# A change to a kernel

A Trainium2 kernel in raw Bass. Each change is traced through the code before it is run; then its result is given, and at the end why.

## The inputs

From the reference program:

~~~python
kernel_name = 'mk_vit_tower_d1_tok_img256_r4_a5154c'
~~~

The reference program's inputs, by name, type and shape:

~~~text
x: float32 [16, 1, 224, 224]
L0_tok_pe_w: float32 [64, 1, 4, 4]
L0_tok_pe_b: float32 [64]
L0_tok_pe_ng: float32 [64]
L0_tok_pe_nb: float32 [64]
L0_tok_n1g: float32 [2, 64]
L0_tok_n1b: float32 [2, 64]
L0_tok_qkv_w: float32 [2, 192, 64]
L0_tok_qkv_b: float32 [2, 192]
L0_tok_rpb: float32 [2, 169, 8]
L0_tok_proj_w: float32 [2, 64, 64]
L0_tok_proj_b: float32 [2, 64]
L0_tok_n2g: float32 [2, 64]
L0_tok_n2b: float32 [2, 64]
L0_tok_w1: float32 [2, 256, 64]
L0_tok_b1: float32 [2, 256]
L0_tok_w2: float32 [2, 64, 256]
L0_tok_b2: float32 [2, 64]
L0_attn_W_fused: float32 [195, 64]
L0_attn_W0: float32 [64, 256]
L0_attn_W1: float32 [256, 64]
L0_attn_P0: float32 [64, 256]
L0_attn_P1: float32 [256, 64]
L0_ffn_gate_w: float32 [64, 8]
L0_ffn_gate_b: float32 [8]
L0_ffn_w1: float32 [8, 64, 256]
L0_ffn_b1: float32 [8, 256]
L0_ffn_w2: float32 [8, 256, 64]
L0_ffn_b2: float32 [8, 64]
~~~

## The kernel

This version passes the check below. Parts that the changes do not touch are left out, as marked.

~~~python
from contextlib import ExitStack
import concourse.bass as bass
from concourse import mybir
F32 = mybir.dt.float32
I32 = mybir.dt.int32
ALU = mybir.AluOpType
ACT = mybir.ActivationFunctionType
AX = mybir.AxisListType
B = 16
C = 64
WS = 7
NW = 8
N = WS * WS
SIDE = NW * WS
NH = 8
# ... lines 16 to 18 left out
PAIRS = NW // 2
HALF = 64
P = 128
GROUPS = B * NW
UNCUT = B * (NW - 1)
# ... lines 24 to 28 left out
T = SIDE * SIDE
CH = 16
# ... lines 31 to 37 left out
TILES = 4
SIZE = TILES * P
SETS = TOKENS // SIZE
# ... lines 41 to 46 left out
class Steps:
    def __init__(self, sem, per):
        self.sem, self.per, self.base, self.n = sem, per, 0, 0
    def start(self, group):
        self.base, self.n = group * self.per, 0
# ... lines 52 to 54 left out
    def wait(self, engine):
        engine.wait_ge(self.sem, self.base + self.n)
    def end(self):
        assert self.n == self.per, (self.n, self.per)
# ... lines 59 to 68 stand in the diff
def settle(engine):
    engine.nop(nofuse=True)
def ones_row(ap):
    return ap[C:C + 1]
def tokens(ap, half):
    return ap.rearrange("(p w) t c -> w t p c", w=2)[half]
def swin_block(nc, k, V, src, dst):
    with ExitStack() as ctx:
        def sb(name, shape, dt=F32):
            return ctx.enter_context(nc.sbuf_tensor(f"{name}_{k}", shape, dt))
        def sem(name):
            return ctx.enter_context(nc.semaphore(f"{name}_{k}"))
        banks = [ctx.enter_context(nc.psum_tensor(f"bank{i}_{k}", [P, 512], F32)) for i in range(8)]
        ps_a, ps_pt1, ps_c, ps_d, ps_s0, ps_s1, ps_pt0, ps_o = banks
# ... lines 83 to 95 left out
        head_mask = sb("head_mask", [C, NH])
        masks = sb("masks", [HALF + N, 3, N])
# ... lines 98 to 100 left out
        patches = sb("patches", [PIX + 1, 2, NW, HALF]) if k == 0 else None
        xa = sb("xa", [P, 2, PAIRS, C])
        xr = sb("xr", [P, 2, PAIRS, C])
        xt = sb("xt", [P, 512])
# ... lines 105 to 110 stand in the diff
        row_max = sb("row_max", [P, 2, NH])
# ... lines 112 to 118 stand in the diff
        norms = {}
        for name in ("pe", "ln1", "ln2"):
            norms[name] = dict(
                xc=sb(f"{name}_xc", [P, PAIRS, C]), sq=sb(f"{name}_sq", [P, PAIRS, C]),
                xn=sb(f"{name}_xn", [P, PAIRS, C]), s=sb(f"{name}_s", [P, PAIRS]),
                m=sb(f"{name}_m", [P, PAIRS]), ss=sb(f"{name}_ss", [P, PAIRS]),
                var=sb(f"{name}_var", [P, PAIRS]), rstd=sb(f"{name}_rstd", [P, PAIRS]),
                chain=Steps(sem(f"{name}_chain"), 9 if name == "pe" else 7), rstd_ready=sem(f"{name}_rstd"))
# ... lines 127 to 129 left out
        prep_act = sem("prep_act")
        row_moved = sem("row_moved")
        x_in = [sem("x_in0"), sem("x_in1")]
        xp_psum = sem("xp_psum")
        xr_ready, xt_psum, xt_ready = sem("xr_ready"), sem("xt_psum"), sem("xt_ready")
        qk_psum, qk_ready, v_psum = sem("qk_psum"), sem("qk_ready"), sem("v_psum")
        v_ready, k_ready = sem("v_ready"), sem("k_ready")
        s_psum, max_ready, shifted, exp_ready = sem("s_psum"), sem("max_ready"), sem("shifted"), sem("exp_ready")
        p_psum, pt_ready, pv_done = sem("p_psum"), sem("pt_ready"), sem("pv_done")
        rec_ready, oa_ready, ot_psum, ot_ready = sem("rec_ready"), sem("oa_ready"), sem("ot_psum"), sem("ot_ready")
        proj_psum, x1_ready, t2_psum, xt2_ready = sem("proj_psum"), sem("x1_ready"), sem("t2_psum"), sem("xt2_ready")
        h_psum, h_ready, y_psum, out_ready = sem("h_psum"), sem("h_ready"), sem("y_psum"), sem("out_ready")
# ... lines 142 to 167 stand in the diff
            def _(sp):
                def load(out, in_):
                    sp.dma_start(out, in_).then_inc(loaded, 16)
# ... lines 171 to 184 left out
                if k == 0:
# ... lines 186 to 188 left out
                    sp.dma_start(pe_shift[:, :], V["pe_nb"].rearrange("(a c) -> a c", a=1).broadcast_to([P, C])).then_inc(loaded, 16)
                sp.wait_ge(prep_act, 1)
# ... lines 191 to 199 left out
                if k == 1:
                    sp.dma_start(masks[HALF:HALF + N, :, :], V["masks"].rearrange("m q k -> q m k")).then_inc(bias_set, 16)
# ... lines 202 to 205 left out
            def _(pool):
# ... lines 207 to 209 left out
                nc.gpsimd.memset(head_mask[:, :], 1.0).then_inc(prep_pe, 1)
# ... lines 211 to 213 left out
                nc.gpsimd.affine_select(out=head_mask[:, :], in_=head_mask[:, :], compare_op=ALU.is_ge, fill=0.0,
                                        base=0, pattern=[[-HD, NH]], channel_multiplier=1).then_inc(prep_pe, 1)
                pool.wait_ge(prep_pe, 6)
                nc.gpsimd.affine_select(out=head_mask[:, :], in_=head_mask[:, :], compare_op=ALU.is_ge, fill=0.0,
                                        base=HD - 1, pattern=[[HD, NH]], channel_multiplier=-1).then_inc(prep_pe, 1)
                q2 = q_rows[HALF:P, :, :, :].rearrange("p u w q -> p (u w) q")
                nc.gpsimd.affine_select(out=q2, in_=q2, compare_op=ALU.not_equal, fill=1.0, base=-(N - 1),
                                        pattern=[[0, 2 * NW], [1, HALF]], channel_multiplier=1).then_inc(prep_pe, 1)
            @block.vector
            def _(dve):
                for t in (w_qkv, w_proj, w_up):
# ... lines 225 to 230 stand in the diff
                nc.vector.memset(xa[:, :, :, :], 0.0)
                for t in (xt, ot, xt2):
                    nc.vector.memset(t[C:P, :], 1.0)
# ... lines 234 to 239 left out
                else:
                    nc.vector.memset(masks[0:HALF, :, :], 0.0).then_inc(prep, 1)
# ... lines 242 to 244 left out
                nc.vector.memset(v_blk[HALF:P, :, :, :, HV + HD:HV + HD + 1], 1.0)
                dve.wait_ge(loaded, 16 * (16 if k == 0 else 12))
                dve.wait_ge(pe_fold, 1)
                nc.vector.tensor_tensor(folded[:, 0:3 * C], ps_a[0:1, 0:3 * C], bias_in[:, 0:3 * C], ALU.add).then_inc(prep, 1)
                nc.vector.tensor_tensor(folded[:, 3 * C:], ps_c[0:1, 0:F], bias_in[:, 3 * C:], ALU.add).then_inc(prep, 1)
                nc.vector.tensor_scalar(w_qkv[0:C, :], w_qkv[0:C, :], norm_g[:, 0:1], None, ALU.mult).then_inc(prep, 1)
                nc.vector.tensor_scalar(w_up[0:C, :], w_up[0:C, :], norm_g[:, 1:2], None, ALU.mult).then_inc(prep, 1)
                dve.wait_ge(prep, 8)
# ... lines 253 to 268 stand in the diff
            c.wait(eng)
            c.did(nc.vector.tensor_tensor(T["xc"][:, :, :], x, T["m"][:, :].unsqueeze(2).broadcast_to([P, PAIRS, C]), ALU.subtract))
            c.wait(eng)
            c.did(nc.vector.tensor_tensor(T["sq"][:, :, :], T["xc"][:, :, :], T["xc"][:, :, :], ALU.mult))
            c.wait(eng)
# ... lines 274 to 286 stand in the diff
            T = norms[name]
            eng.wait_ge(T["chain"].sem, g * T["chain"].per + 6)
            nc.gpsimd.tensor_tensor(T["rstd"][:, :], T["var"][:, :], neghalf[:, :], ALU.pow).then_inc(T["rstd_ready"], 1)
        PE_N, LN_N = norms["pe"]["chain"].per, 7
        def x_present(eng, group):
            if k == 0:
# ... lines 293 to 298 stand in the diff
                after(sp, xp_psum, g - 1)
                sp.dma_start(patches[0:PIX, u, :, 0:N],
                             src[:, bass.ds(g, 1), :, :].rearrange("x g w t -> x (g w) t")).then_inc(x_in[u], 16)
            else:
                after(sp, norms["ln1"]["chain"].sem, (g - 2) * LN_N + LN_N)
                settle(sp)
                after(sp, xr_ready, g - 1)
                for half in range(2):
                    sp.dma_start(xa[HALF * half:HALF * half + N, u, :, :],
                                 tokens(src[bass.ds(g, 1)].rearrange("g w t c -> (g w) t c"), half)).then_inc(x_in[u], 16)
        def sync_store(sp, group):
            g, u = group.g, group.odd
            sp.wait_ge(out_ready, g + 1)
            for half in range(2):
                sp.dma_start(tokens(dst[bass.ds(g, 1)].rearrange("g w t c -> (g w) t c"), half),
                             xo[HALF * half:HALF * half + N, u, :, :]).then_inc(stored[u], 16)
# ... lines 315 to 321 stand in the diff
            i.then_inc(xp_psum, 1)
        def pe_transpose(pe, out, x):
            settle(pe)
            for p in range(PAIRS):
                i = nc.tensor.transpose(out[0:C, p * P:(p + 1) * P], x[:, p, :], ident[:, :])
            return i
        def pe_xt(pe, group):
# ... lines 329 to 334 stand in the diff
            nc.tensor.matmul(ps_a[:, :], w_qkv[:, 0:2 * C], xt[:, :], start=True, stop=True).then_inc(qk_psum, 1)
        def pe_v(pe, group):
            pe.wait_ge(qk_ready, group.g * 2 + 2)
            for p in range(PAIRS):
                i = nc.tensor.matmul(ps_a[:, p * C:(p + 1) * C], xt[:, p * P:(p + 1) * P], w_qkv[:, 2 * C:3 * C],
                                     start=True, stop=True)
            i.then_inc(v_psum, 1)
        def pe_scores(pe, group, p):
            g, u = group.g, group.odd
            if p == 0:
                pe.wait_ge(qk_ready, g * 2 + 2)
                pe.wait_ge(k_ready, g + 1)
            after(pe, shifted, g * 4 + (p - 1))
            for half in range(2):
# ... lines 349 to 355 stand in the diff
            g = group.g
            pe.wait_ge(exp_ready, g * 4 + (p + 1))
            after(pe, pt_ready, g * 4 + (p - 1))
            for hp in range(NH // 2):
                i = nc.tensor.transpose(ps_pt[p % 2][:, hp * P:(hp + 1) * P],
                                        probs[:, p % 2, 2 * hp:2 * hp + 2, :].rearrange("p a b -> p (a b)"), ident[:, :])
            i.then_inc(p_psum, 1)
        def pe_pv(pe, group, p):
            g, u = group.g, group.odd
            pe.wait_ge(pt_ready, g * 4 + (p + 1))
            if p == 0:
                pe.wait_ge(v_ready, g + 1)
                after(pe, oa_ready, g)
            for half in range(2):
                for hp in range(NH // 2):
                    at = (p * 4 + hp) * 2 * HV
                    i = nc.tensor.matmul(ps_o[HALF * half:HALF * half + HALF, at:at + 2 * HV],
                                         probs_t[:, p % 2, hp, HALF * half:HALF * half + HALF],
                                         v_blk[:, u, 2 * p + half, hp, :], start=True, stop=True)
            i.then_inc(pv_done, 1)
# ... lines 376 to 396 stand in the diff
            pe.wait_ge(h_ready, group.g * 2 + 2)
            for p in range(PAIRS):
                out = ps_c[:, p * C:(p + 1) * C]
                for f in range(2):
                    nc.tensor.matmul(out, hid[:, f, p * P:(p + 1) * P], w_down[:, f, :], start=(f == 0), stop=False)
                i = nc.tensor.matmul(out, ones1[:, :], b_down[:, :], start=False, stop=True)
            i.then_inc(y_psum, 1)
        def act_xt(act, group):
            g = group.g
            act.wait_ge(xt_psum, g + 1)
            after(act, v_psum, g)
            nc.scalar.copy(xt[0:C, :], ps_a[0:C, :]).then_inc(xt_ready, 1)
        def act_qk(act, group):
            g, u = group.g, group.odd
            act.wait_ge(qk_psum, g + 1)
            after(act, s_psum, g * 4 - 4)
            nc.scalar.copy(q_rows[0:C, u, :, :].rearrange("p w q -> p (w q)"), ps_a[0:C, :]).then_inc(qk_ready, 1)
            after(act, k_ready, g)
            nc.scalar.copy(kt[:, :], ps_a[C:2 * C, :]).then_inc(qk_ready, 1)
        def act_exp(act, group, p):
            act.wait_ge(shifted, group.g * 4 + (p + 1))
            nc.scalar.activation(probs[:, p % 2, :, 0:N], probs[:, p % 2, :, 0:N], ACT.Exp).then_inc(exp_ready, 1)
        def act_pt(act, group, p):
            g = group.g
            act.wait_ge(p_psum, g * 4 + (p + 1))
            after(act, pv_done, g * 4 + (p - 1))
            nc.scalar.copy(probs_t[:, p % 2, :, :].rearrange("p a b -> p (a b)"), ps_pt[p % 2][:, :]).then_inc(pt_ready, 1)
        def act_ot(act, group):
# ... lines 425 to 451 stand in the diff
            s = ps_s[p % 2][:, 0:KEYS].rearrange("p (h n) -> p h n", h=NH)
            nc.vector.tensor_reduce(row_max[:, p % 2, :], s, AX.X, ALU.max).then_inc(max_ready, 1)
            after(dve, p_psum, g * 4 + (p - 1))
            dve.wait_ge(max_ready, g * 4 + (p + 1))
            nc.vector.tensor_tensor(probs[:, p % 2, :, 0:N], s, row_max[:, p % 2, :].unsqueeze(2).broadcast_to([P, NH, N]),
                                    ALU.subtract).then_inc(shifted, 1)
        def dve_v(dve, group):
# ... lines 459 to 463 left out
            for half in range(2):
                rows = v[HALF * half:HALF * half + HALF]
                nc.vector.tensor_copy(blk[0:HALF, half, :, :, 0:HD], rows[:, :, 0:NH:2, :])
                i = nc.vector.tensor_copy(blk[HALF:P, half, :, :, HV:HV + HD], rows[:, :, 1:NH:2, :])
            i.then_inc(v_ready, 1)
        def dve_oa(dve, group):
            g = group.g
            dve.wait_ge(pv_done, g * 4 + 4)
            o = ps_o[:, 0:PAIRS * NH * HV].rearrange("p (a v) -> p a v", v=HV)
            nc.vector.reciprocal(rec[:, :].unsqueeze(2), o[:, :, HD:HV]).then_inc(rec_ready, 1)
            dve.wait_ge(rec_ready, g + 1)
            after(dve, ot_psum, g)
# ... lines 476 to 494 stand in the diff
            after(pool, x1_ready, group.g - 1)
            settle(pool)
            nc.gpsimd.tensor_copy(xr[:, group.odd, :, :], xa[:, group.odd, :, :]).then_inc(xr_ready, 1)
        def pool_keys(pool, group):
            g, u = group.g, group.odd
            pool.wait_ge(qk_ready, g * 2 + 2)
            after(pool, s_psum, g * 4 - 4)
# ... lines 502 to 670 stand in the diff
            return ctx.enter_context(nc.sbuf_tensor("f_" + name, shape, dt))
        def sem(name):
            return ctx.enter_context(nc.semaphore("f_" + name))
# ... lines 674 to 688 left out
        xn = sb("xn", [P, 2, C])
# ... lines 690 to 692 left out
        rows = sb("rows", [P, CH, QKV3])
# ... lines 694 to 716 left out
        with nc.Block() as block:
            @block.sync
            def _(sp):
                sp.dma_start(w_f[:, :], V["w_fused_t"]).then_inc(loaded, 16)
                for j, (a, b) in enumerate((("W0_t", "P0_t"), ("W1", "P1"))):
                    for t, n in ((st[2 * j], a), (wp[:, j], b)):
                        src = V[n].rearrange("(s f) c -> s (f c)", s=FS).unsqueeze(0).broadcast_to([B, FS, FI * C])
                        sp.dma_start(t[:, :, :].rearrange("p f c -> p (f c)") , src).then_inc(loaded, 16)
            @block.gpsimd
            def _(pool):
# ... lines 727 to 740 left out
            def _(dve):
                nc.vector.memset(m0[:, :, :], 0.0)
                nc.vector.memset(m1[:, :, :], 0.0)
                nc.vector.memset(flag[:, :], 1).then_inc(flag_ready, 1)
                dve.wait_ge(loaded, 16 * 5)
                nc.vector.tensor_tensor(s0[:, :, :], s0[:, :, :], wp[:, 0], ALU.add)
                nc.vector.tensor_tensor(s1[:, :, :], s1[:, :, :], wp[:, 1], ALU.add)
        def chunks(eng, chunk, skipped=None):
# ... lines 749 to 763 left out
        with nc.Block() as block:
            @block.sync
            def _(sp):
                def chunk(sp, i):
# ... lines 768 to 775 left out
                    sp.dma_start(rows[:, :, :].rearrange("p t c -> p (t c)"),
                                 scratch.rearrange("b t c -> b (t c)").unsqueeze(1).broadcast_to([B, FS, CH * QKV3])).then_inc(rows_in, 16)
                    sp.dma_start(res[:, :, :].rearrange("p t c -> p (t c)"),
                                 x[:, bass.ds(at, CH), :].rearrange("b t c -> b (t c)").unsqueeze(1).broadcast_to([B, FS, CH * C])).then_inc(rows_in, 16)
# ... lines 780 to 786 left out
            def _(pe):
                def chunk(pe, i):
                    pe.wait_ge(pre.sem, i * pre.per + 7)
                    settle(pe)
                    for j in range(2):
                        nc.tensor.transpose(ps_t[0:C, j * P:(j + 1) * P], xn[:, j, :], ident[:, :]).then_inc(xt_psum, 1)
# ... lines 793 to 796 left out
                    with pe.Fori(0, CH) as t:
                        n = i * CH + t
                        pe.wait_ge(per_step.sem, n * per_step.per + 4)
                        for j, e in enumerate(eights(prod_b)):
                            last = nc.tensor.matmul(ps_pred[:, :], same_image[:, :], e, start=(j == 0), stop=(j == 3))
                        last.then_inc(pred_psum, 1)
                        pe.wait_ge(g_ready, n + 1)
                        for j, e in enumerate(eights(prod_g)):
                            last = nc.tensor.matmul(ps_out[:, :], same_image[:, :], e, start=(j == 0), stop=(j == 3))
                        last.then_inc(out_psum, 1)
# ... lines 807 to 810 left out
            def _(act):
                def chunk(act, i):
                    act.wait_ge(xt_psum, i * 2 + 2)
                    nc.scalar.copy(xnt[:, :], ps_t[0:C, 0:2 * P]).then_inc(xt_ready, 1)
# ... lines 815 to 820 left out
                    with act.Fori(0, CH // 2) as t2:
                        for u in range(2):
# ... lines 823 to 825 left out
                            nc.scalar.copy(now[:, u, :], rows[:, bass.ds(t, 1), :].rearrange("p t c -> p (t c)")).then_inc(now_ready, 1)
# ... lines 827 to 832 left out
            def _(dve):
                tt, ts, red = nc.vector.tensor_tensor, nc.vector.tensor_scalar, nc.vector.tensor_reduce
                def norms(c, i):
# ... lines 836 to 870 left out
                def one(c, n, t, u):
# ... lines 872 to 943 left out
            def _(pool):
                def chunk(pool, i):
# ... lines 946 to 949 left out
                    with pool.Fori(0, CH // 2) as t2:
                        for u in range(2):
# ... lines 952 to 956 left out
                            nc.gpsimd.tensor_scalar(om[:, :], sig[:, :], -1.0, 1.0, ALU.mult, ALU.add).then_inc(pool_ds, 1)
# ... lines 958 to 968 left out
def experts(nc, V, x, out):
    with ExitStack() as ctx:
        def sb(name, shape, dt=F32):
            return ctx.enter_context(nc.sbuf_tensor("e_" + name, shape, dt))
        def sem(name):
            return ctx.enter_context(nc.semaphore("e_" + name))
        banks = [ctx.enter_context(nc.psum_tensor(f"e_bank{i}", [P, 512], F32)) for i in range(8)]
# ... lines 976 to 991 left out
        xr = sb("xr", [P, 2, TILES, C])
        xc, sq, xn = sb("xc", [P, TILES, C]), sb("sq", [P, TILES, C]), sb("xn", [P, TILES, C])
        s, m, ss, var, rstd = [sb(n, [P, TILES]) for n in ("s", "m", "ss", "var", "rstd")]
        xt = sb("xt", [P, 2, SIZE])
        top, low, first, total, share, pos, kept = [sb(n, [P, TILES]) for n in
                                                    ("top", "low", "first", "total", "share", "pos", "kept")]
        z, ez, eq, choice, place = [sb(n, [P, TILES, E]) for n in ("z", "ez", "eq", "choice", "place")]
        before = sb("before", [P, TILES + 1, E])
# ... lines 1000 to 1005 left out
        x_in, stored = [sem("x_in0"), sem("x_in1")], [sem("stored0"), sem("stored1")]
        ln = Steps(sem("ln"), 7)
        pick = Steps(sem("pick"), 17)
        end = Steps(sem("end"), 7)
        rstd_ready, xt_psum, xt_ready, logit_psum, ez_ready = [sem(n) for n in (
            "rstd_ready", "xt_psum", "xt_ready", "logit_psum", "ez_ready")]
        choice_psum, count_psum, choice_ready = sem("choice_psum"), sem("count_psum"), sem("choice_ready")
        xr_ready = sem("xr_ready")
# ... lines 1014 to 1016 left out
        with nc.Block() as block:
            @block.sync
            def _(sp):
# ... lines 1020 to 1030 left out
            def _(pool):
# ... lines 1032 to 1048 left out
            def _(dve):
                nc.vector.memset(w1[C:P, :, :], 0.0).then_inc(zeroed, 1)
                dve.wait_ge(zeroed, 1)
                nc.vector.memset(w1[C:C + E, :, :], OFF).then_inc(zeroed, 1)
                nc.vector.memset(b2[:, :], 0.0).then_inc(zeroed, 1)
                nc.vector.memset(xt[C:P, :, :], 1.0)
                for e in range(E):
                    nc.vector.memset(rank[:, :, e:e + 1], float(E - e))
# ... lines 1057 to 1062 left out
        def sync_load(sp, group):
            u = group.odd
            after(sp, ln.sem, (group.g - 2) * ln.per + ln.per)
            settle(sp)
            after(sp, xr_ready, group.g - 1)
            settle(sp)
            sp.dma_start(xg[:, u, :, :], tiles(x_t, group.g)).then_inc(x_in[u], 16)
        def sync_store(sp, group):
            u = group.odd
            sp.wait_ge(end.sem, group.g * end.per + end.per)
            settle(sp)
            sp.dma_start(tiles(out_t, group.g), res[:, u, :, :]).then_inc(stored[u], 16)
        def pe_xt(pe, group):
            pe.wait_ge(ln.sem, group.g * ln.per + ln.per)
            settle(pe)
            for t in range(TILES):
                i = nc.tensor.transpose(ps_t[0:C, t * P:(t + 1) * P], xn[:, t, :], ident[:, :])
            i.then_inc(xt_psum, 1)
# ... lines 1081 to 1099 left out
        def pe_hidden(pe, group, n):
            g, u = group.g, group.odd
            e, half = n // 2, n % 2
# ... lines 1103 to 1114 left out
        def pe_out(pe, group, n):
            g, u = group.g, group.odd
            e, half = n // 2, n % 2
# ... lines 1118 to 1135 left out
        def act_xt(act, group):
            act.wait_ge(xt_psum, group.g + 1)
            after(act, hid_used, group.g * UNITS - UNITS)
            nc.scalar.copy(xt[0:C, group.odd, :], ps_t[0:C, :]).then_inc(xt_ready, 1)
        def act_exp(act, group):
            act.wait_ge(pick.sem, group.g * pick.per + 2)
            nc.scalar.activation(ez[:, :, :], z[:, :, :], ACT.Exp).then_inc(ez_ready, 1)
# ... lines 1143 to 1232 left out
        def steps(eng, step, a_only, c_only):
# ... lines 1234 to 1239 left out
            last = Group(SETS // 2 - 1, 1)
            step(eng, last, False, True)
            c_only(eng, last)
        with nc.Block() as block:
            @block.sync
            def _(sp):
                def step(sp, group, a, c):
                    if a:
                        sync_load(sp, group.next())
                    if c:
                        sync_store(sp, group.prev())
# ... lines 1251 to 1254 left out
            def _(pe):
                def a_only(pe, group):
                    pe_xt(pe, group)
                    pe_logits(pe, group)
                    pe_choice(pe, group)
                def step(pe, group, a, c):
# ... lines 1261 to 1274 left out
            def _(act):
                def a_only(act, group):
                    act_xt(act, group)
                    act_exp(act, group)
                    act_choice(act, group)
                def step(act, group, a, c):
# ... lines 1281 to 1290 left out
            def _(dve):
                def a_only(dve, group):
                    dve_norm(dve, group)
                    dve_choose(dve, group)
                    dve_count(dve, group)
                def step(dve, group, a, c):
# ... lines 1297 to 1308 left out
            def _(pool):
                steps(pool, lambda pool, group, a, c: pool_rstd(pool, group.next()) if a else None,
                      pool_rstd, lambda pool, group: None)
def shift_windows(nc, src, dst):
# ... lines 1313 to 1317 left out
    last = NW - 1
# ... lines 1319 to 1322 left out
        for rows, old_rows, down in ((slice(0, KEEP), slice(SHIFT, WS), 0), (slice(KEEP, WS), slice(0, SHIFT), 1)):
# ... lines 1324 to 1334 left out
def unshift_windows(nc, src, dst):
# ... lines 1336 to 1339 left out
    last = NW - 1
# ... lines 1341 to 1350 left out
        for rows, at in ((slice(0, KEEP), slice(SIDE - KEEP, SIDE)), (slice(KEEP, WS), slice(0, SHIFT))):
# ... lines 1352 to 1356 left out
def move_images(nc, name, image):
    with nc.semaphore(name + "_0") as s0, nc.semaphore(name + "_1") as s1, nc.Block() as block:
        def half(eng, sem, first):
# ... lines 1360 to 1365 left out
        def _(sp):
            half(sp, s0, 0)
        @block.scalar
        def _(act):
            half(act, s1, B // 2)
def vit_tower(nc, V, out):
    def dram(name, shape):
        return nc.dram_tensor(name, shape, F32, kind="Internal").ap()
    windows = [GROUPS, NW, N, C]
    first, shifted, second = dram("first", windows), dram("shifted_in", windows), dram("second", windows)
# ... lines 1376 to 1393 left out
    for i, rows in enumerate(cuts):
# ... lines 1395 to 1397 left out
    masks = np.stack([np.where(part[w][:, None] != part[w][None, :], np.float32(-100), np.float32(0))[::-1]
                      for w in ((0, NW - 1), (NW - 1, 0), (NW - 1, NW - 1))])
# ... lines 1400 to 1418 left out
~~~

## The check

Each version is built for the chip and then run in the instruction-level simulator with its race detector on. The run must end, and the outputs must be finite and agree with the reference within bounds. A version can fail by a data race, a semaphore race, a deadlock, NaN or inf, wrong values, a read of memory that it has not written, or a refusal by the build. The simulator fills memory that was never written with NaN and refuses most reads of bytes that still belong to an earlier tile.

## Change 1, to the kernel above

~~~diff
--- before.py
+++ after.py
@@ -59,10 +59,12 @@
 class Group:
     def __init__(self, half, odd):
         self.half, self.odd, self.g = half, odd, half * 2 + odd
+    def on(self, by):
+        return Group(self.half + (self.odd + by) // 2, (self.odd + by) % 2)
     def next(self):
-        return Group(self.half, 1) if not self.odd else Group(self.half + 1, 0)
+        return self.on(1)
     def prev(self):
-        return Group(self.half, 0) if self.odd else Group(self.half - 1, 1)
+        return self.on(-1)
 def after(engine, sem, value):
     if not isinstance(value, int) or value > 0:
         engine.wait_ge(sem, value)
@@ -105,6 +107,7 @@
         kt = sb("kt", [C, 512])
         q_rows = sb("q_rows", [P, 2, NW, HALF])
         k_rows = sb("k_rows", [P, 2, NW, NH, N])
+        low_k_rows = sb("low_k_rows", [P, 2, NW, NH, N]) if k else None
         v_blk = sb("v_blk", [P, 2, NW, NH // 2, 2 * HV])
         probs = sb("probs", [P, 2, NH, HALF])
         probs_t = sb("probs_t", [P, 2, NH // 2, P])
@@ -112,7 +115,7 @@
         rec = sb("rec", [P, PAIRS * NH])
         oa = sb("oa", [P, PAIRS, C])
         ot = sb("ot", [P, 512])
-        x1 = sb("x1", [P, PAIRS, C])
+        x1 = sb("x1", [P, 2, PAIRS, C])
         xt2 = sb("xt2", [P, 512])
         hid = sb("hid", [P, 2, 512])
         xo = sb("xo", [P, 2, PAIRS, C])
@@ -142,26 +145,18 @@
         stored = [sem("stored0"), sem("stored1")]
         bias_set = sem("bias_set")
         pe_fold = sem("pe_fold")
-        bias_step = sem("bias_step")
-        def fill_bias(dve, last_row):
+        def fill_bias():
             first = k_rows[HALF:HALF + N, 0, 0, :, :]
-            n = 0
             for u in range(2):
                 for w in range(NW):
-                    kind = (2 if last_row else 0) + (1 if w == NW - 1 else 0)
-                    if (u, w) == (0, 0):
-                        continue
-                    out = k_rows[HALF:HALF + N, u, w, :, :]
-                    if k == 0 or kind == 0:
-                        nc.vector.tensor_copy(out, first).then_inc(bias_step, 1)
-                    else:
-                        m = masks[HALF:HALF + N, kind - 1, :].unsqueeze(1).broadcast_to([N, NH, N])
-                        nc.vector.tensor_tensor(out, first, m, ALU.add).then_inc(bias_step, 1)
-                    n += 1
-            if last_row:
-                dve.wait_ge(bias_step, 2 * n)
-                m = masks[HALF:HALF + N, 1, :].unsqueeze(1).broadcast_to([N, NH, N])
-                nc.vector.tensor_tensor(first, first, m, ALU.add).then_inc(bias_step, 1)
+                    for low, rows in enumerate((k_rows, low_k_rows)[:k + 1]):
+                        kind = 2 * low + (w == NW - 1)
+                        out = rows[HALF:HALF + N, u, w, :, :]
+                        if k and kind:
+                            m = masks[HALF:HALF + N, kind - 1, :].unsqueeze(1).broadcast_to([N, NH, N])
+                            nc.vector.tensor_tensor(out, first, m, ALU.add)
+                        elif (u, w) != (0, 0):
+                            nc.vector.tensor_copy(out, first)
         with nc.Block() as block:
             n_loads = 12 if k else 15
             @block.sync
@@ -225,6 +220,9 @@
                     nc.vector.memset(t[:, :], 0.0).then_inc(zeroed, 1)
                 nc.vector.memset(ones1[:, :], 1.0)
                 nc.vector.memset(k_rows[:, :, :, :, :], 0.0).then_inc(prep_act, 1)
+                if k:
+                    nc.vector.memset(low_k_rows[:, :, :, :, :], 0.0).then_inc(prep_act, 1)
+                    dve.wait_ge(prep_act, 2)
                 nc.vector.memset(v_blk[0:HALF, :, :, :, :], 0.0).then_inc(prep, 1)
                 nc.vector.memset(v_blk[HALF:P, :, :, :, :], 0.0).then_inc(prep, 1)
                 nc.vector.memset(probs[:, :, :, :], 0.0)
@@ -253,16 +251,16 @@
                 dve.wait_ge(row_moved, 32)
                 nc.vector.tensor_scalar(w_qkv[:, 0:C], w_qkv[:, 0:C], float(HD) ** -0.5, None, ALU.mult)
                 dve.wait_ge(bias_set, 16 * (WS * NH + (k == 1)))
-                fill_bias(dve, last_row=False)
+                fill_bias()
             @block.tensor
             def _(pe):
                 pe.wait_ge(loaded, 16 * (16 if k == 0 else 12))
                 nc.tensor.matmul(ps_a[0:1, 0:3 * C], norm_b[:, 0:1], w_qkv[0:C, :], start=True, stop=True)
                 nc.tensor.matmul(ps_c[0:1, 0:F], norm_b[:, 1:2], w_up[0:C, :], start=True, stop=True).then_inc(pe_fold, 1)
-        def norm(eng, name, group, x, affine=False, x_wait=None):
-            T, g = norms[name], group.g
+        def norm_stats(eng, name, group, x):
+            T = norms[name]
             c = T["chain"]
-            c.start(g)
+            c.start(group.g)
             c.did(nc.vector.tensor_reduce(T["s"][:, :], x, AX.X, ALU.add))
             c.wait(eng)
             c.did(nc.vector.tensor_scalar(T["m"][:, :], T["s"][:, :], 1.0 / C, None, ALU.mult))
@@ -274,13 +272,18 @@
             c.did(nc.vector.tensor_reduce(T["ss"][:, :], T["sq"][:, :, :], AX.X, ALU.add))
             c.wait(eng)
             c.did(nc.vector.tensor_scalar(T["var"][:, :], T["ss"][:, :], 1.0 / C, EPS, ALU.mult, ALU.add))
-            eng.wait_ge(T["rstd_ready"], g + 1)
+        def norm_apply(eng, name, group, affine=False):
+            T = norms[name]
+            c = T["chain"]
+            eng.wait_ge(T["rstd_ready"], group.g + 1)
             out = T["xn"][:, :, :]
             c.did(nc.vector.tensor_tensor(out, T["xc"][:, :, :], T["rstd"][:, :].unsqueeze(2).broadcast_to([P, PAIRS, C]), ALU.mult))
             if affine:
                 c.wait(eng)
                 c.did(nc.vector.tensor_tensor(out, out, pe_gain[:, :].unsqueeze(1).broadcast_to([P, PAIRS, C]), ALU.mult))
                 c.wait(eng)
+                after(eng, xr_ready, group.g - 1)
+                after(eng, norms["ln1"]["chain"].sem, (group.g - 2) * LN_N + 3)
                 c.did(nc.vector.tensor_tensor(xa[:, group.odd, :, :], out, pe_shift[:, :].unsqueeze(1).broadcast_to([P, PAIRS, C]), ALU.add))
             c.end()
         def rsqrt(eng, name, g):
@@ -293,6 +296,8 @@
                 eng.wait_ge(norms["pe"]["chain"].sem, group.g * PE_N + PE_N)
             else:
                 eng.wait_ge(x_in[group.odd], group.half * 32 + 32)
+        def rows_of(group):
+            return low_k_rows if k and group.low else k_rows
         def sync_load(sp, group):
             g, u = group.g, group.odd
             if k == 0:
@@ -315,7 +320,7 @@
         def pe_patch(pe, group):
             g, u = group.g, group.odd
             pe.wait_ge(x_in[u], group.half * 16 + 16)
-            after(pe, v_ready, g)
+            after(pe, v_ready, g - 1)
             for p in range(PAIRS):
                 i = nc.tensor.matmul(ps_a[:, p * C:(p + 1) * C], patches[:, u, 2 * p:2 * p + 2, :], w_pe[:, :],
                                      start=True, stop=True)
@@ -329,6 +334,8 @@
             g = group.g
             pe.wait_ge(norms["ln1"]["chain"].sem, g * LN_N + LN_N)
             after(pe, v_ready, g)
+            if k == 0 and not (isinstance(g, int) and g + 1 >= GROUPS):
+                pe.wait_ge(norms["pe"]["chain"].sem, (g + 1) * PE_N + 3)
             pe_transpose(pe, ps_a, norms["ln1"]["xn"]).then_inc(xt_psum, 1)
         def pe_qk(pe, group):
             pe.wait_ge(xt_ready, group.g + 1)
@@ -349,7 +356,7 @@
                 w = 2 * p + half
                 i = nc.tensor.matmul(ps_s[p % 2][HALF * half:HALF * half + HALF, 0:KEYS],
                                      q_rows[:, u, w, :],
-                                     k_rows[:, u, w, :, :].rearrange("p h n -> p (h n)"),
+                                     rows_of(group)[:, u, w, :, :].rearrange("p h n -> p (h n)"),
                                      start=True, stop=True)
             i.then_inc(s_psum, 1)
         def pe_probs_t(pe, group, p):
@@ -376,21 +383,21 @@
         def pe_ot(pe, group):
             g = group.g
             pe.wait_ge(oa_ready, g + 1)
-            after(pe, out_ready, g)
-            pe_transpose(pe, ps_c, oa).then_inc(ot_psum, 1)
+            after(pe, h_ready, g * 2)
+            pe_transpose(pe, ps_d, oa).then_inc(ot_psum, 1)
         def pe_proj(pe, group):
             g = group.g
             pe.wait_ge(ot_ready, g + 1)
-            after(pe, h_ready, g * 2)
             for p in range(PAIRS):
                 i = nc.tensor.matmul(ps_d[:, p * C:(p + 1) * C], ot[:, p * P:(p + 1) * P], w_proj[:, :],
                                      start=True, stop=True)
             i.then_inc(proj_psum, 1)
         def pe_xt2(pe, group):
             pe.wait_ge(norms["ln2"]["chain"].sem, group.g * LN_N + LN_N)
-            pe_transpose(pe, ps_c, norms["ln2"]["xn"]).then_inc(t2_psum, 1)
+            pe_transpose(pe, ps_d, norms["ln2"]["xn"]).then_inc(t2_psum, 1)
         def pe_up(pe, group):
             pe.wait_ge(xt2_ready, group.g + 1)
+            after(pe, out_ready, group.g)
             for f, bank in enumerate((ps_c, ps_d)):
                 nc.tensor.matmul(bank[:, :], w_up[:, f * P:(f + 1) * P], xt2[:, :], start=True, stop=True).then_inc(h_psum, 1)
         def pe_down(pe, group):
@@ -425,27 +432,27 @@
             g = group.g
             act.wait_ge(ot_psum, g + 1)
             after(act, proj_psum, g)
-            nc.scalar.copy(ot[0:C, :], ps_c[0:C, :]).then_inc(ot_ready, 1)
+            nc.scalar.copy(ot[0:C, :], ps_d[0:C, :]).then_inc(ot_ready, 1)
         def act_xt2(act, group):
             g = group.g
             act.wait_ge(t2_psum, g + 1)
             after(act, h_psum, g * 2)
-            nc.scalar.copy(xt2[0:C, :], ps_c[0:C, :]).then_inc(xt2_ready, 1)
+            nc.scalar.copy(xt2[0:C, :], ps_d[0:C, :]).then_inc(xt2_ready, 1)
         def act_gelu(act, group):
             g = group.g
             after(act, y_psum, g)
             for f, bank in enumerate((ps_c, ps_d)):
                 act.wait_ge(h_psum, g * 2 + (f + 1))
                 nc.scalar.activation(hid[:, f, :], bank[:, :], ACT.Gelu).then_inc(h_ready, 1)
-        def dve_pe_norm(dve, group):
-            g = group.g
-            dve.wait_ge(xp_psum, g + 1)
-            after(dve, xr_ready, g - 1)
-            norm(dve, "pe", group, ps_a[:, 0:PAIRS * C].rearrange("p (a c) -> p a c", a=PAIRS), affine=True)
-        def dve_ln1(dve, group):
+        def dve_pe_stats(dve, group):
+            dve.wait_ge(xp_psum, group.g + 1)
+            norm_stats(dve, "pe", group, ps_a[:, 0:PAIRS * C].rearrange("p (a c) -> p a c", a=PAIRS))
+        def dve_ln1_stats(dve, group):
             x_present(dve, group)
+            norm_stats(dve, "ln1", group, xa[:, group.odd, :, :])
+        def dve_ln1_apply(dve, group):
             after(dve, xt_psum, group.g)
-            norm(dve, "ln1", group, xa[:, group.odd, :, :])
+            norm_apply(dve, "ln1", group)
         def dve_shift(dve, group, p):
             g = group.g
             dve.wait_ge(s_psum, g * 4 + (p + 1))
@@ -476,19 +483,21 @@
             nc.vector.tensor_tensor(oa[:, :, :].rearrange("p a (h d) -> p (a h) d", d=HD), o[:, :, 0:HD],
                                     rec[:, :].unsqueeze(2).broadcast_to([P, PAIRS * NH, HD]), ALU.mult).then_inc(oa_ready, 1)
         def dve_x1(dve, group):
-            g = group.g
+            g, u = group.g, group.odd
             dve.wait_ge(proj_psum, g + 1)
             dve.wait_ge(xr_ready, g + 1)
-            nc.vector.tensor_tensor(x1[:, :, :], xr[:, group.odd, :, :], ps_d[:, 0:PAIRS * C].rearrange("p (a c) -> p a c", a=PAIRS),
+            nc.vector.tensor_tensor(x1[:, u, :, :], xr[:, u, :, :], ps_d[:, 0:PAIRS * C].rearrange("p (a c) -> p a c", a=PAIRS),
                                     ALU.add).then_inc(x1_ready, 1)
             dve.wait_ge(x1_ready, g + 1)
-            after(dve, t2_psum, g)
-            norm(dve, "ln2", group, x1[:, :, :])
+            norm_stats(dve, "ln2", group, x1[:, u, :, :])
+        def dve_ln2_apply(dve, group):
+            after(dve, t2_psum, group.g)
+            norm_apply(dve, "ln2", group)
         def dve_out(dve, group):
             g, u = group.g, group.odd
             dve.wait_ge(y_psum, g + 1)
             after(dve, stored[u], group.half * 32)
-            nc.vector.tensor_tensor(xo[:, u, :, :], x1[:, :, :], ps_c[:, 0:PAIRS * C].rearrange("p (a c) -> p a c", a=PAIRS),
+            nc.vector.tensor_tensor(xo[:, u, :, :], x1[:, u, :, :], ps_c[:, 0:PAIRS * C].rearrange("p (a c) -> p a c", a=PAIRS),
                                     ALU.add).then_inc(out_ready, 1)
         def pool_residual(pool, group):
             x_present(pool, group)
@@ -502,169 +511,124 @@
             settle(pool)
             src_k = kt[:, :].rearrange("p (w q) -> p w q", w=NW)[:, :, 0:N]
             for h in range(NH):
-                i = nc.gpsimd.tensor_scalar(k_rows[0:C, u, :, h, :], src_k, head_mask[:, h:h + 1], 1.0, ALU.mult, ALU.mult)
+                i = nc.gpsimd.tensor_scalar(rows_of(group)[0:C, u, :, h, :], src_k, head_mask[:, h:h + 1], 1.0, ALU.mult, ALU.mult)
             i.then_inc(k_ready, 1)
-        def run(first, last):
-            def steps(eng, step, a_only, c_only):
-                f = Group(first // 2, 0)
-                a_only(eng, f)
-                step(eng, f, True, False)
-                with eng.Fori(first // 2, last // 2 - 1) as i:
-                    step(eng, Group(i, 1), True, True)
-                    step(eng, Group(i + 1, 0), True, True)
-                end = Group(last // 2 - 1, 1)
-                step(eng, end, False, True)
-                c_only(eng, end)
-            with nc.Block() as block:
-                @block.sync
-                def _(sp):
-                    def step(sp, group, a, c):
-                        if a:
-                            sync_load(sp, group.next())
-                        if c:
-                            sync_store(sp, group.prev())
-                    steps(sp, step, sync_load, sync_store)
-                    for u in range(2):
-                        sp.wait_ge(stored[u], last // 2 * 32)
-                @block.tensor
-                def _(pe):
-                    def a_only(pe, group):
-                        if k == 0:
-                            pe_patch(pe, group)
-                        pe_xt(pe, group)
-                        pe_qk(pe, group)
-                        pe_v(pe, group)
-                    def step(pe, group, a, c):
-                        nxt = group.next() if a else None
-                        prv = group.prev() if c else None
-                        if a and k == 0:
-                            pe_patch(pe, nxt)
-                        pe_scores(pe, group, 0)
-                        if c:
-                            pe_ot(pe, prv)
-                        pe_scores(pe, group, 1)
-                        pe_probs_t(pe, group, 0)
-                        if c:
-                            pe_proj(pe, prv)
-                        if a:
-                            pe_xt(pe, nxt)
-                        pe_pv(pe, group, 0)
-                        pe_scores(pe, group, 2)
-                        pe_probs_t(pe, group, 1)
-                        if a:
-                            pe_qk(pe, nxt)
-                        pe_pv(pe, group, 1)
-                        pe_scores(pe, group, 3)
-                        if c:
-                            pe_xt2(pe, prv)
-                        pe_probs_t(pe, group, 2)
-                        if a:
-                            pe_v(pe, nxt)
-                        pe_pv(pe, group, 2)
-                        if c:
-                            pe_up(pe, prv)
-                        pe_probs_t(pe, group, 3)
-                        pe_pv(pe, group, 3)
-                        if c:
-                            pe_down(pe, prv)
-                    def c_only(pe, group):
-                        pe_ot(pe, group)
-                        pe_proj(pe, group)
-                        pe_xt2(pe, group)
-                        pe_up(pe, group)
-                        pe_down(pe, group)
-                    steps(pe, step, a_only, c_only)
-                @block.scalar
-                def _(act):
-                    def a_only(act, group):
-                        act_xt(act, group)
-                        act_qk(act, group)
-                    def step(act, group, a, c):
-                        nxt = group.next() if a else None
-                        prv = group.prev() if c else None
-                        if c:
-                            act_ot(act, prv)
-                        act_exp(act, group, 0)
-                        if a:
-                            act_xt(act, nxt)
-                        act_pt(act, group, 0)
-                        act_exp(act, group, 1)
-                        if a:
-                            act_qk(act, nxt)
-                        act_pt(act, group, 1)
-                        act_exp(act, group, 2)
-                        if c:
-                            act_xt2(act, prv)
-                        act_pt(act, group, 2)
-                        act_exp(act, group, 3)
-                        act_pt(act, group, 3)
-                        if c:
-                            act_gelu(act, prv)
-                    def c_only(act, group):
-                        act_ot(act, group)
-                        act_xt2(act, group)
-                        act_gelu(act, group)
-                    steps(act, step, a_only, c_only)
-                @block.vector
-                def _(dve):
-                    def a_only(dve, group):
-                        if k == 0:
-                            dve_pe_norm(dve, group)
-                        dve_ln1(dve, group)
-                        dve_v(dve, group)
-                    def step(dve, group, a, c):
-                        nxt = group.next() if a else None
-                        prv = group.prev() if c else None
-                        if a and k == 0:
-                            dve_pe_norm(dve, nxt)
-                        dve_shift(dve, group, 0)
-                        if a:
-                            dve_ln1(dve, nxt)
-                        dve_shift(dve, group, 1)
-                        if c:
-                            dve_x1(dve, prv)
-                        dve_shift(dve, group, 2)
-                        dve_shift(dve, group, 3)
-                        if a:
-                            dve_v(dve, nxt)
-                        dve_oa(dve, group)
-                        if c:
-                            dve_out(dve, prv)
-                    def c_only(dve, group):
-                        dve_x1(dve, group)
-                        dve_out(dve, group)
-                    steps(dve, step, a_only, c_only)
-                @block.gpsimd
-                def _(pool):
-                    def a_only(pool, group):
-                        if k == 0:
-                            rsqrt(pool, "pe", group.g)
-                        rsqrt(pool, "ln1", group.g)
-                        pool_keys(pool, group)
-                    def step(pool, group, a, c):
-                        nxt = group.next() if a else None
-                        prv = group.prev() if c else None
-                        pool_residual(pool, group)
-                        if a and k == 0:
-                            rsqrt(pool, "pe", nxt.g)
-                        if a:
-                            rsqrt(pool, "ln1", nxt.g)
-                        if c:
-                            rsqrt(pool, "ln2", prv.g)
-                        if a:
-                            pool_keys(pool, nxt)
-                    def c_only(pool, group):
-                        rsqrt(pool, "ln2", group.g)
-                    steps(pool, step, a_only, c_only)
-        if k == 0:
-            run(0, GROUPS)
-        else:
-            run(0, UNCUT)
-            with nc.Block() as block:
-                @block.vector
-                def _(dve):
-                    fill_bias(dve, last_row=True)
-            run(UNCUT, GROUPS)
+        BACK, AHEAD = 2, 3
+        def steps(eng, step):
+            def one(group, low):
+                def do(piece, by, *rest):
+                    other = group.on(by)
+                    if isinstance(other.g, int):
+                        if not 0 <= other.g < GROUPS:
+                            return
+                        other.low = other.g >= UNCUT
+                    else:
+                        other.low = low
+                    piece(eng, other, *rest)
+                step(do)
+            def run(first, last, low=False):
+                with eng.Fori(first // 2, last // 2) as i:
+                    one(Group(i, 0), low)
+                    one(Group(i, 1), low)
+            def peel(first, last):
+                for g in range(first, last):
+                    one(Group(g // 2, g % 2), None)
+            start = 2 * BACK
+            if k == 0:
+                stop = GROUPS - AHEAD - 1
+                peel(-AHEAD, start)
+                run(start, stop)
+                peel(stop, GROUPS + BACK)
+            else:
+                stop, again, stop2 = UNCUT - AHEAD - 1, UNCUT, GROUPS - AHEAD - 1
+                peel(-AHEAD, start)
+                run(start, stop)
+                peel(stop, again)
+                run(again, stop2, low=True)
+                peel(stop2, GROUPS + BACK)
+        with nc.Block() as block:
+            @block.sync
+            def _(sp):
+                def step(do):
+                    do(sync_load, 3)
+                    do(sync_store, -2)
+                steps(sp, step)
+                for u in range(2):
+                    sp.wait_ge(stored[u], GROUPS // 2 * 32)
+            @block.tensor
+            def _(pe):
+                def step(do):
+                    do(pe_scores, 0, 2)
+                    do(pe_v, 1)
+                    do(pe_probs_t, 0, 1)
+                    do(pe_ot, -1)
+                    do(pe_pv, 0, 0)
+                    do(pe_scores, 0, 3)
+                    do(pe_down, -2)
+                    do(pe_probs_t, 0, 2)
+                    do(pe_proj, -1)
+                    if k == 0:
+                        do(pe_patch, 3)
+                    do(pe_pv, 0, 1)
+                    do(pe_scores, 1, 0)
+                    do(pe_xt, 2)
+                    do(pe_probs_t, 0, 3)
+                    do(pe_pv, 0, 2)
+                    do(pe_scores, 1, 1)
+                    do(pe_xt2, -1)
+                    do(pe_probs_t, 1, 0)
+                    do(pe_qk, 2)
+                    do(pe_pv, 0, 3)
+                    do(pe_up, -1)
+                steps(pe, step)
+            @block.scalar
+            def _(act):
+                def step(do):
+                    do(act_gelu, -2)
+                    do(act_ot, -1)
+                    do(act_pt, 0, 1)
+                    do(act_exp, 0, 2)
+                    do(act_pt, 0, 2)
+                    do(act_exp, 0, 3)
+                    do(act_xt, 2)
+                    do(act_pt, 0, 3)
+                    do(act_exp, 1, 0)
+                    do(act_xt2, -1)
+                    do(act_pt, 1, 0)
+                    do(act_qk, 2)
+                    do(act_exp, 1, 1)
+                steps(act, step)
+            @block.vector
+            def _(dve):
+                def step(do):
+                    do(dve_oa, -1)
+                    do(dve_shift, 0, 2)
+                    do(dve_v, 1)
+                    do(dve_ln1_stats, 2)
+                    do(dve_shift, 0, 3)
+                    do(dve_x1, -1)
+                    do(dve_ln1_apply, 2)
+                    do(dve_out, -2)
+                    if k == 0:
+                        do(dve_pe_stats, 3)
+                    do(dve_shift, 1, 0)
+                    do(dve_ln2_apply, -1)
+                    if k == 0:
+                        do(lambda dve, group: norm_apply(dve, "pe", group, affine=True), 3)
+                    do(dve_shift, 1, 1)
+                steps(dve, step)
+            @block.gpsimd
+            def _(pool):
+                def rstd(name):
+                    return lambda pool, group: rsqrt(pool, name, group.g)
+                def step(do):
+                    do(rstd("ln1"), 2)
+                    do(rstd("ln2"), -1)
+                    do(pool_residual, 1)
+                    if k == 0:
+                        do(rstd("pe"), 3)
+                    do(pool_keys, 2)
+                steps(pool, step)
 def fast_weights(nc, V, x, scratch):
     with ExitStack() as ctx:
         def sb(name, shape, dt=F32):
~~~

### Trace

1. Hunks in order.
- `Group.on(by)` replaces the hand-written `next`/`prev`.
- `low_k_rows` is added for k=1, and `x1` is doubled by parity.
- `fill_bias()` now fills `k_rows` and, for k=1, `low_k_rows`. `bias_step` is gone.
- A memset of `low_k_rows` increments `prep_act`, and DVE waits for 2.
- `norm` splits into `norm_stats` (6 steps) and `norm_apply` (1 or 3). The `xr_ready` wait and a new `ln1` chain wait sit before the write of `xa`.
- `rows_of` picks the key buffer.
- `pe_patch` waits `v_ready` at `g - 1` instead of `g`.
- `pe_xt` waits additionally on the `pe` chain at `(g + 1) * PE_N + 3`.
- The `ot` and `xt2` transposes move from `ps_c` to `ps_d`. `pe_ot` takes the `h_ready` wait and `pe_up` takes the `out_ready` wait.
- ACT copies and `x1` users follow those moves.
- One block with `peel`/`run` and offsets -2 to 3 replaces `run(first, last)`.

2. Indices. `Group(-2, 1).g` is -3, and `on(3)` gives half -2 + 4//2 = 0, odd 0, so g=0. For k=0, GROUPS = 16*8 = 128 and stop = 124, giving peel -3..3, run 4..123, peel 124..129. Trip 4 reaches back to 2, and trip 123 reaches ahead to 126, all in range. For k=1, UNCUT = 112: run 4..107 reaches 110, peel 108..111, run 112..123 with `low=True`, peel 124..129. The group 110 seen as low from 112 belongs only to `sync_store`, `pe_down`, `act_gelu` and `dve_out`, none of which calls `rows_of`. Indices hold.

3. Is `low_k_rows` filled before use? Its memset is followed by `dve.wait_ge(prep_act, 2)`. The bias rows 64..112 come from `fill_bias` after `bias_set`, and rows 0..63 from `pool_keys` in the later block before `k_ready`. For (u,w)=(0,0), low=1, kind is 2, so `tensor_tensor(out, first, m)` writes it. `first` itself is never rewritten. Both inputs start at partition 64, the same quadrant, so the Vector hang rule does not apply. Growth is 2*8*8*49*4 = 25088 bytes per partition, small against the 208 KiB usable.

4. Does the split chain count? Stats call `did` for s, m, xc, sq, ss, var: 6. Apply adds 1 for `ln1`/`ln2` and 3 for `pe`, so 7 and 9, matching `Steps`. Each apply follows its stats in the same DVE step, with only other chains between, so `base` and `n` survive.

5. `xa` reuse: for g=2, apply waits `xr_ready` 1 and `ln1` chain 0*7+3 = 3, the xc subtract of group 0, the last read of `xa`. That is complete. `x1` by parity: `dve_out(g-2)` precedes `x1` of group g in DVE program order, two steps later, and `out_ready` reaches PE before the work feeding that `x1`.

6. `ps_d`: ot(g-1) waits `h_ready` 2(g-1), so gelu(g-2) has read it. proj waits `ot_ready`, xt2 waits the `ln2` chain, which follows `x1`, and up waits `xt2_ready`. `ps_c`: up(g-1) waits `out_ready` g-1, so `dve_out(g-2)` has read it. This move is ordered.

7. Deadlock in a middle step g. Pool order is rstd ln1(g+2), rstd ln2(g-1), residual(g+1), rstd pe(g+3), keys(g+2). DVE reaches ln1 stats(g+2), then x1(g-1), then ln1 apply, matching Pool's order. residual(g+1) waits `x1_ready` g, already issued. PE xt(g+2) needs ln1 apply(g+2) and pe stats(g+3), which needs patch(g+3), issued earlier on PE. No cycle appears.

8. `ps_a`, middle step g, k=0. PE order on this bank is v(g+1), patch(g+3), xt(g+2), qk(g+2). patch(g+3) waits `v_ready` (g+3)-1 = g+2, so `dve_v(g+1)` has read the bank. xt(g+2) waits `pe` chain (g+3)*9+3, so the stats of g+3 have finished with it. Earlier, xt(g+1) had waited for stats of g+2 in the same way, so patch(g+3) cannot meet stats(g+2). Ordered, but this protection runs through an xt between consecutive patches.

9. Is there an xt between the first patches? The peeled trips, k=0, PE:
- Trip -3: every piece with offset below 3 names a negative group and returns. Only `do(pe_patch, 3)` runs, for group 0: wait `x_in[0]` >= 16, `after(pe, v_ready, -1)` emits nothing, four matmuls into `ps_a`, `xp_psum` = 1.
- Trip -2: scores(-2), v(-1), probs_t, ot, pv, down and proj return. patch runs for group 1: wait `x_in[1]` >= 0*16+16, then `after(pe, v_ready, 0)`. `after` emits only if `value > 0`, so no wait. Four matmuls write `ps_a[:, 0:256]`. Only then comes xt(0), with its `pe` chain wait of 1*9+3.

10. Who reads `ps_a` meanwhile? DVE trip -3 runs `dve_pe_stats` for group 0: `dve.wait_ge(xp_psum, 1)`, then `tensor_reduce(T["s"], x...)` and, after two chain steps, the subtract into `xc`, both with x = `ps_a[:, 0:256]`. Nothing makes PE's patch(1) wait for `pe` chain 3.

11. Could the load hold patch(1) back? `sync_load` for k=0 has `after(sp, xp_psum, g - 1)`, which for g=1 is 0 and emits nothing. SP's trips -3 and -2 issue load(0) and load(1) one after the other, since `sync_store` returns for -5 and -4. So `x_in[1]` comes without any DVE progress. Before the change, the wait was `v_ready` >= g, 1 for group 1, which covered this; now no edge exists.

12. patch(2) in trip -1 is fine: `v_ready` >= 1 and xt(0)'s chain 12 precede it. The gap is at group 1 alone. There PE writes the same bank, columns and quadrants that VectorE reads. The Trainium skill's PSUM page calls a TensorE write with a VectorE read of one bank and quadrant a collision that hardware does not arbitrate. If patch(1) lands before the subtract, group 0 also gets wrong values.

13. Weighing. The gap in step 10 exists on every schedule as a missing order and occurs at the very start of k=0. The wrong values are its consequence, timing permitting. Indices, chain counts, `ps_c`/`ps_d` and the key buffers closed. The forecast is a data race on `ps_a` between `pe_patch` of group 1 and `dve_pe_stats` of group 0.

Verdict before the run: it fails with a data race (chance of passing: 5 in 100).

### Result

The version failed with a data race.

~~~text
PsumBankConflict: PSUM bank conflict (core 0): DVE READ(bank0_0) and the earlier PE WRITE(bank0_0) both use PSUM bank 0, partitions 0-31, and nothing orders them: the earlier instruction is PE instruction #10 and engine DVE is only synchronized with PE instructions through #6.
Prior Instruction I-327 :  PE Matmult out=[dt.float32@bank0_0_set+192:[[512, 128], [1, 64]]] in=[dt.float32@w_pe_0_set:[[64, 17], [1, 64]], dt.float32@patches_0_set+896:[[1024, 17], [1, 128]]] start_tensor_calc=True stop_tensor_calc=True tile_size=(32, 128) tile_position=(0, 0)  update:S[xp_psum_0]++1
Current Instruction I-2203 : DVE TensorReduce wait:S[xp_psum_0]>=1 out=[dt.float32@pe_s_0_set:[[4, 128], [1, 4]]] in=[dt.float32@bank0_0_set:[[512, 128], [64, 4], [1, 64]]] op=AluOpType.add axis=AxisListType.X  update:S[pe_chain_0]++1
~~~

## Trying a fix

Step 10 found it. PE instruction #10 is the last `pe_patch` matmul of group 1 (`patches_0_set+896`, `bank0_0_set+192`); I-2203 is group 0's `dve_pe_stats` reduce, ordered only through #6 by `xp_psum` >= 1. Patch(g) must wait for group g-1's third `pe` step.

~~~diff
--- before.py
+++ after.py
@@ -322,4 +322,5 @@
             pe.wait_ge(x_in[u], group.half * 16 + 16)
             after(pe, v_ready, g - 1)
+            after(pe, norms["pe"]["chain"].sem, (g - 1) * PE_N + 3)
             for p in range(PAIRS):
                 i = nc.tensor.matmul(ps_a[:, p * C:(p + 1) * C], patches[:, u, 2 * p:2 * p + 2, :], w_pe[:, :],
~~~

For group 1 the wait is `pe` chain 3, reached when the subtract into `xc`, the last read of `ps_a`, is done; group 0 gets -6 and no wait. From group 2 on, an earlier `pe_xt` already waited for the same count, so no cycle is added. The main risk is a fault hidden behind this one, chiefly in k=1 with its second key buffer, or in left-out lines. Chance of passing: 83 in 100.

The patched version passed the check.

The pass confirms that the added wait closes the reported conflict and that no second fault appears in the simulator; the patched version was not run on a chip. The patch cures the fault: group 1's matmuls now follow the subtract into `xc`, the last read of group 0's patch sums in `ps_a`. It is not the last read of the bank for group 0: `act_xt`, `act_qk` and `dve_v` read `ps_a` for that group later. The patch gives up only the overlap of the two conflicting accesses, and no part of the change.

## Why change 1 failed

The deciding rule is on the Trainium skill's PSUM page: a TensorE write and a VectorE read of one bank and quadrant at once raise a collision, and the reader mostly gets wrong data. Before the change `after(pe, v_ready, g)` had value 1 for group 1, met only by `dve_v(0)`, which follows group 0's statistics. On hardware the result depends on timing: accesses that overlap collide, and matmuls of group 1 that land before group 0's reads replace the values those reads need, even without an overlap.

The trace in hindsight. Steps 9 to 11 decided it, and the message confirms the pair of accesses named there. Step 12's "The gap is at group 1 alone" holds too: from group 2 on, the count in the patched line has already been waited for in an earlier `pe_xt`.

Step 5 is false in "two steps later": `dve_out(g-2)` runs in step g and `dve_x1` of group g in step g+1, one step later. The order still holds, since `pe_up` of g-1 waits `out_ready` g-1 before `pe_proj` of g. Its "the last read of `xa`" holds for `ln1` alone: `pool_residual` reads `xa` too, and the `xr_ready` wait covers that read.

No second fault was named, and none showed. The pass of the patched version bears out steps 6 and 7 in the simulator. Step 4 rests on `did` (lines 52 to 54) and step 8 on the start of `dve_v` (lines 459 to 463), which are left out; the missing wait itself is in printed lines.

To carry over. When a pipeline is deepened and a wait on an earlier group is loosened because another wait covers the steady state, run the peeled first trips by hand: check that the covering wait, or one of the second writer's own, comes between the first two writes of the shared buffer, and which waits drop out at value 0 or below.
